# A change to a kernel

A Trainium2 kernel in Tile for eight cores. Each change is traced through the code before it is run; then its result is given, and at the end why.

## The inputs

From the reference program:

~~~python
kernel_name = 'mk_decoder_postln_d1_seqx_r8_79860c'
~~~

The reference program's inputs, by name, type and shape, before any split over the cores:

~~~text
x: bfloat16 [16, 56, 512]
ctx_4096: bfloat16 [16, 1500, 512]
L0_attn_norm_w: bfloat16 [512]
L0_attn_in_proj_w: bfloat16 [18560, 512]
L0_attn_conv_w: bfloat16 [10240, 4]
L0_attn_conv_b: bfloat16 [10240]
L0_attn_dt_bias: bfloat16 [128]
L0_attn_A_log: bfloat16 [128]
L0_attn_Dp: bfloat16 [128]
L0_attn_gnorm_w: bfloat16 [8192]
L0_attn_out_proj_w: bfloat16 [512, 8192]
L0_ffn_W_base: bfloat16 [512, 512]
L0_ffn_b_base: bfloat16 [512]
L0_ffn_W_router: bfloat16 [8, 512]
L0_ffn_lora_A: bfloat16 [8, 16, 512]
L0_ffn_lora_B: bfloat16 [8, 512, 16]
~~~

## The kernel

This version passes the check below. Parts that the changes do not touch are left out, as marked.

~~~python
from concourse import bass, mybir
from concourse.kernels.custom_comms.mesh import tile_mesh_alltoall_device
AF = mybir.ActivationFunctionType
OP = mybir.AluOpType
AX = mybir.AxisListType
ET = mybir.EngineType
bf = mybir.dt.bfloat16
f32 = mybir.dt.float32
GROUPS = [list(range(8))]
EPS = 1e-5
LNEXP = "natural_log_exp_and_others"
def input_shard_spec():
    return {}
def kernel(tc, ins, outs):
    nc = tc.nc
    V, A, G, T, SY = nc.vector, nc.scalar, nc.gpsimd, nc.tensor, nc.sync
    ins = {k: v[tuple(slice(None) for _ in v.shape)] for k, v in ins.items()}
    x = ins["x"]
    ctx = ins["ctx_4096"]
    W = ins["L0_attn_in_proj_w"]
    out = outs[0]
    with (
        tc.tile_pool(name="const", bufs=1) as cp,
        tc.tile_pool(name="work", bufs=2) as wp,
        tc.tile_pool(name="psum", bufs=8, space=bass.MemoryType.PSUM) as pp,
        tc.manual_schedule(engines={ET.PE, ET.Activation, ET.DVE, ET.Pool, ET.SP}),
    ):
        def ps(shape, dt=f32, name="ps"):
            return pp.tile(shape, dt, name=name, tag="ps")
        ones = cp.tile([128, 512], bf, name="ones")
        V.memset(ones[:], 1.0)
        ident = cp.tile([128, 128], bf, name="ident")
        G.memset(ident[:], 0.0)
        U = cp.tile([112, 112], bf, name="U")
        V.memset(U[:], 1.0)
        mCB = cp.tile([112, 112], bf, name="mCB")
        V.memset(mCB[:], 1.0)
        epsc = cp.tile([128, 1], f32, name="epsc")
        V.memset(epsc[:], EPS)
        one1 = cp.tile([1, 1], f32, name="one1")
        V.memset(one1[:], 1.0)
        nX = 6
        Xs = [cp.tile([128, 8, 60], bf, name=f"X{i}") for i in range(nX)]
# ... lines 44 to 46 left out
        def warm(n):
            for _ in range(n):
                T.matmul(junk[:], lhsT=ones[:, 0:128], rhs=ones[:], start=True, stop=True)
        warm(9)
        nw = cp.tile([128, 4], bf, name="nw")
        A.dma_start(out=nw[:], in_=ins["L0_attn_norm_w"].rearrange("(k p) -> p k", p=128))
        xT = [cp.tile([128, 4, 448], bf, name=f"xT{h}") for h in range(2)]
        xn = cp.tile([128, 4, 448], bf, name="xn")
        def load_xT(h):
            SY.dma_start_transpose(out=xT[h][:], in_=x[8 * h : 8 * h + 8].rearrange("b s d -> (b s) d"))
        load_xT(0)
        pid = nc.sync.partition_id()
        def loadT(name, row0, n):
            t = cp.tile([128, 4, n], bf, name=name)
            SY.dma_start_transpose(out=t[:], in_=W[bass.ds(row0, n), :])
            return t
        WB = loadT("WB", pid * 128 + 16384, 128)
        load_xT(1)
        Wdt = loadT("Wdt", pid * 16 + 18432, 16)
        WC = loadT("WC", pid * 128 + 17408, 128)
# ... lines 67 to 71 left out
        WoT = cp.tile([128, 8, 512], bf, name="WoT")
        SY.dma_start_transpose(out=WoT[:], in_=ins["L0_attn_out_proj_w"][:, bass.ds(pid * 1024, 1024)])
        KT = [cp.tile([128, 4, 1504], bf, name=f"KT{h}") for h in range(2)]
        KTt = [cp.tile([128, 4, 16], bf, name=f"KTt{h}") for h in range(2)]
        Mraw = cp.tile([128, 4 * 1792], bf, name="Mraw")
        M = [Mraw[0:112, q * 1792 : (q + 1) * 1792].rearrange("p (a i) -> p a i", a=16) for q in range(4)]
        VV0 = cp.tile([128, 2, 6, 512], bf, name="VV0")
        VV = [VV0[:], Mraw[:, 0:6144].rearrange("p (g c d) -> p g c d", g=2, c=6)]
        xo = cp.tile([128, 512], bf, name="xo")
        RA = cp.tile([128, 4, 144], bf, name="RA")
        WbT = cp.tile([128, 4, 512], bf, name="WbT")
        LB = cp.tile([128, 512], bf, name="LB")
# ... lines 84 to 87 left out
        SY.dma_start_transpose(out=RA[:, :, 0:128], in_=ins["L0_ffn_lora_A"].rearrange("e r d -> (e r) d"))
        SY.dma_start_transpose(out=WbT[:], in_=ins["L0_ffn_W_base"][:, :])
# ... lines 90 to 95 left out
        cw = cp.tile([128, 10, 4], bf, name="cw")
        cb = cp.tile([128, 10], bf, name="cb")
# ... lines 98 to 100 left out
        alog = cp.tile([112, 16], bf, name="alog")
        G.dma_start(out=alog[:], in_=ins["L0_attn_A_log"][bass.ds(pidg * 16, 16)].unsqueeze(0).to_broadcast([112, 16]))
        dtb = cp.tile([112, 16], bf, name="dtb")
        G.dma_start(out=dtb[:], in_=ins["L0_attn_dt_bias"][bass.ds(pidg * 16, 16)].unsqueeze(0).to_broadcast([112, 16]))
        G.dma_start(out=cw[:, 0:8, :], in_=cwd[bass.ds(pidg * 1024, 1024), :].rearrange("(k p) f -> p k f", p=128))
        diag = [cp.tile([128, 4, 128], bf, name=f"diag{j}") for j in range(10)]
        def mk_diag(eng, j):
            eng.tensor_tensor(
                out=diag[j][:],
                in0=ident[:].unsqueeze(1).to_broadcast([128, 4, 128]),
                in1=cw[:, j, :].unsqueeze(2).to_broadcast([128, 4, 128]),
                op=OP.mult,
            )
# ... lines 114 to 118 left out
        dpt = cp.tile([128, 8], bf, name="dpt")
        dps = ins["L0_attn_Dp"][bass.ds(pidg * 16, 16)].rearrange("(k two) -> two k", two=2)
        for i in range(2):
            G.dma_start(out=dpt[64 * i : 64 * i + 64, :], in_=dps[i : i + 1, :].to_broadcast([64, 8]))
        gw = cp.tile([128, 8], bf, name="gw")
        G.dma_start(out=gw[:], in_=ins["L0_attn_gnorm_w"][bass.ds(pidg * 1024, 1024)].rearrange("(k p) -> p k", p=128))
        nwf = cp.tile([128, 4], f32, name="nwf")
        cwf = cp.tile([128, 10, 4], f32, name="cwf")
        cbf = cp.tile([128, 10], f32, name="cbf")
        gwf = cp.tile([128, 8], f32, name="gwf")
        dpf = cp.tile([128, 8], f32, name="dpf")
        triX = cp.tile([112, 56, 16], bf, name="triX")
        ident2 = cp.tile([128, 128], bf, name="ident2")
        Aneg = cp.tile([112, 16], f32, name="Aneg")
        SI = cp.tile([128, 64], bf, name="SI")
        SIf = cp.tile([128, 64], f32, name="SIf")
        SW = cp.tile([128, 128], f32, name="SW")
        bb = cp.tile([1, 512], bf, name="bb")
        dt = [cp.tile([112, 4, 16], f32, name=f"dt{h}") for h in range(2)]
        rsb = [cp.tile([128, 448], f32, name=f"rsb{h}") for h in range(2)]
        L = cp.tile([112, 4, 16, 56], bf, name="L")
        send = cp.tile([128, 8, 4, 56], bf, name="send")
        recvs = [cp.tile([128, 8, 4, 56], bf, name=f"recv{h}") for h in range(2)]
        hT = xT
        s2 = cp.tile([128, 4, 448], bf, name="s2")
        am1 = [t[0:112, 2 * i : 2 * i + 2, :].rearrange("p a b -> p (a b)").rearrange("p (i a) -> p i a", a=16) for t in (xn, s2) for i in range(2)]
        def rms_scale(h):
            p = ps([128, 448])
            for d in range(4):
                T.matmul(p[:], lhsT=ones[:, 0:128], rhs=s2[:, d, :], start=d == 0, stop=d == 3)
            A.activation(out=rsb[h][:], in_=p[:], func=AF.Ln, scale=1.0 / 512, bias=epsc[:])
            A.activation(out=rsb[h][:], in_=rsb[h][:], func=AF.Exp, scale=-0.5)
        def dt_mm(src):
            p = ps([112, 4, 16])
            for q in range(4):
                for d in range(4):
                    T.matmul(p[:, q, :], lhsT=src[:, d, q * 112 : q * 112 + 112], rhs=Wdt[:, d, :], start=d == 0, stop=d == 3)
            return p
        def dts(h, p, rst=None):
            z = wp.tile([112, 4, 16], f32, name="z")
            if rst is not None:
                V.tensor_tensor(out=z[:], in0=p[:], in1=rst[:].unsqueeze(2).to_broadcast([112, 4, 16]), op=OP.mult)
                V.tensor_tensor(out=z[:], in0=z[:], in1=dtb[:].unsqueeze(1).to_broadcast([112, 4, 16]), op=OP.add)
            else:
                V.tensor_tensor(out=z[:], in0=p[:], in1=dtb[:].unsqueeze(1).to_broadcast([112, 4, 16]), op=OP.add)
            az = wp.tile([112, 4, 16], f32, name="az")
# ... lines 165 to 168 left out
            aa = wp.tile([112, 4, 16], bf, name="aa")
            V.tensor_tensor(out=aa[:], in0=dt[h][:], in1=Aneg[:].unsqueeze(1).to_broadcast([112, 4, 16]), op=OP.mult)
            return aa
        def seg(q, aa, eng, am=None):
            if am is None:
                am = wp.tile([112, 56, 16], bf, name="am")[:]
            eng.tensor_tensor(
                out=am,
                in0=aa[:, q, :].unsqueeze(1).to_broadcast([112, 56, 16]),
                in1=triX[:],
                op=OP.mult,
            )
            return am
        def seg_exp(q, am):
            for e in range(2):
                p = ps([112, 8, 56])
                T.matmul(p[:], lhsT=U[:], rhs=am.rearrange("p i a -> p a i")[:, e * 8 : e * 8 + 8, :], start=True, stop=True)
                A.activation(out=L[:, q, e * 8 : e * 8 + 8, :], in_=p[:], func=AF.Exp)
        st = {}
        xctr = [0]
        def wsel(kind):
            if kind == "B":
                return WB, 0, 8
            if kind == "C":
                return WC, 0, 9
            return Wh[kind // 2], (kind % 2) * 128, kind
        def proj(src, w, c0):
            p = ps([128, 448])
            for d in range(4):
                T.matmul(p[:], lhsT=w[:, d, c0 : c0 + 128], rhs=src[:, d, :], start=d == 0, stop=d == 3)
            return p
        def s_proj(it, raw=False):
            h, kind = it
            w, c0, j = wsel(kind)
            p = proj(xn if raw else hT[h], w, c0)
            X = Xs[xctr[0] % nX]
            xctr[0] += 1
            src = p[:].rearrange("p (b t) -> p b t", b=8)
            if raw:
                V.tensor_tensor(out=X[:, :, 4:60], in0=src, in1=rsb[0][:].rearrange("p (b t) -> p b t", b=8), op=OP.mult)
            else:
                A.copy(out=X[:, :, 4:60], in_=src)
            st[it] = {"X": X}
        def s_conv(it):
            h, kind = it
            _, _, j = wsel(kind)
            X = st[it]["X"]
            if it in DVE_CONV:
                acc = wp.tile([128, 8, 56], f32, name="acc")
# ... lines 218 to 227 left out
        def s_silu(it):
            h, kind = it
            j = wsel(kind)[2]
            hid = wp.tile([128, 448], bf, name="hid", bufs=7)
            A.activation(out=hid[:], in_=st[it].pop("pc"), func=AF.Silu, bias=cbf[:, j : j + 1])
            st[it]["hid"] = hid
        def s_gate(it):
            h, k = it
            pg = proj(hT[h], Wg[k // 2], (k % 2) * 128)
            sg = wp.tile([128, 448], bf, name="sg", bufs=6)
            A.activation(out=sg[:], in_=pg[:], func=AF.Silu)
            st[it]["sg"] = sg
        def s_tr(it):
            h, k = it
            hid = st[it]["hid"]
            pt = ps([112, 4, 128], bf)
            for q in range(4):
                T.transpose(pt[:, q, :], hid[:, q * 112 : q * 112 + 112], ident[:])
            hd = wp.tile([112, 4, 2, 64], bf, name="hd", bufs=5)
            V.tensor_tensor(
                out=hd[:],
                in0=pt[:].rearrange("p q (a b) -> p q a b", a=2),
                in1=dt[h][:, :, 2 * k : 2 * k + 2].unsqueeze(3).to_broadcast([112, 4, 2, 64]),
                op=OP.mult,
            )
            st[it]["hd"] = hd
        def s_Y(it, sq_eng=None):
            h, k = it
            s = st[it]
            py = ps([128, 448])
            for q in range(4):
                for e in range(2):
                    T.matmul(py[64 * e : 64 * e + 64, q * 112 : q * 112 + 112], lhsT=s["hd"][:, q, e, :], rhs=M[q][:, 2 * k + e, :], start=True, stop=True)
            y1 = wp.tile([128, 448], bf, name="y1")
            V.scalar_tensor_tensor(out=y1[:], in0=s["hid"][:], scalar=dpf[:, k : k + 1], in1=py[:], op0=OP.mult, op1=OP.add)
            yy = wp.tile([128, 448], bf, name="yy", bufs=11)
            V.tensor_tensor(out=yy[:], in0=y1[:], in1=s["sg"][:], op=OP.mult)
            sq = wp.tile([128, 448], bf, name="sq", bufs=3)
            (sq_eng or G).tensor_tensor(out=sq[:], in0=yy[:], in1=yy[:], op=OP.mult)
            s["yy"], s["sq"] = yy, sq
        pss = {}
        def s_ss(it):
            h, k = it
            if k == 0:
                pss[h] = ps([128, 448])
            T.matmul(pss[h][:], lhsT=ones[:, 0:128], rhs=st[it]["sq"][:], start=k == 0, stop=k == 7)
        def cbM(h):
            Bt, Ct = st[(h, "B")]["hid"], st[(h, "C")]["hid"]
            p = ps([112, 4, 112])
            cbm = wp.tile([112, 4, 112], bf, name="cbm", bufs=1)
            for q in range(4):
                T.matmul(p[:, q, :], lhsT=Bt[:, q * 112 : q * 112 + 112], rhs=Ct[:, q * 112 : q * 112 + 112], start=True, stop=True)
            V.tensor_tensor(out=cbm[:], in0=p[:], in1=mCB[:].unsqueeze(1).to_broadcast([112, 4, 112]), op=OP.mult)
            st[(h, "cbm")] = cbm
        def mkM(h, q, eng):
            cbm = st[(h, "cbm")]
            eng.tensor_tensor(
                out=M[q].rearrange("p a (b i) -> p a b i", b=2),
                in0=L[:, q].unsqueeze(2).to_broadcast([112, 16, 2, 56]),
                in1=cbm[:, q].rearrange("p (b i) -> p b i", b=2).unsqueeze(1).to_broadcast([112, 16, 2, 56]),
                op=OP.mult,
            )
        def gnorm(h):
            rs = rsb[h]
            A.activation(out=rs[:], in_=pss[h][:], func=AF.Ln, scale=1.0 / 1024, bias=epsc[:])
            A.activation(out=rs[:], in_=rs[:], func=AF.Exp, scale=-0.5)
            return rs
        def outp(h, po, oc, ks):
            for k in ks:
                T.matmul(po[:], lhsT=WoT[:, k, oc * 128 : oc * 128 + 128], rhs=st[(h, k)]["yy"][:], start=k == 0, stop=k == 7)
        def evac_out(h, po, oc, rs):
            V.tensor_tensor(
                out=send[:, :, oc, :],
                in0=po[:].rearrange("p (s t) -> p s t", s=8),
                in1=rs[:].rearrange("p (s t) -> p s t", s=8),
                op=OP.mult,
            )
        def a2a(h):
            tile_mesh_alltoall_device(
                tc,
                recvs[h][:].rearrange("p r o t -> p r (o t)"),
                send[:].rearrange("p r o t -> p r (o t)"),
                replica_groups=GROUPS,
            )
        x2b = cp.tile([128, 512], bf, name="x2b")
        x1 = cp.tile([128, 512], f32, name="x1")
        Pt = [cp.tile([128, 768], bf, name=f"P{h}") for h in range(2)]
        qTs = [cp.tile([128, 4, 64], bf, name=f"qT{h}") for h in range(2)]
        qlo = [cp.tile([128, 4, 64], bf, name=f"qlo{h}") for h in range(2)]
        jt = {}
        def ln_stats(src, n, lo=0):
            s6 = wp.tile([128, 6], f32, name="bst")
            V.bn_stats(out=s6[lo : lo + n], in_=src)
            mv = wp.tile([128, 2], f32, name="bmv")
            V.bn_aggr(out=mv[lo : lo + n], in_=s6[lo : lo + n])
            r = wp.tile([128, 1], f32, name="brs")
            A.activation(out=r[lo : lo + n], in_=mv[lo : lo + n, 1:2], func=AF.Ln, bias=epsc[lo : lo + n])
            A.activation(out=r[lo : lo + n], in_=r[lo : lo + n], func=AF.Exp, scale=-0.5)
            return mv, r
        def norm(dst, src, mv, r, n, lo=0):
            V.tensor_scalar(out=dst, in0=src, scalar1=mv[lo : lo + n, 0:1], scalar2=r[lo : lo + n], op0=OP.subtract, op1=OP.mult)
        def at_ln(h):
            r, lo = recvs[h], 64 * h
            z = ps([128, 4, 56])
            T.matmul(z[:], lhsT=ident[:], rhs=r[:, 0], start=True, stop=False)
            for d in range(4):
                T.matmul(z[:, d, :], lhsT=xo[lo : lo + 56, d * 128 : d * 128 + 128], rhs=ident2[lo : lo + 56, lo : lo + 56], start=False, stop=False, skip_group_check=True)
            for R in range(1, 8):
                T.matmul(z[:], lhsT=ident[:], rhs=r[:, R], start=False, stop=R == 7)
            zq = wp.tile([128, 4, 2, 56], bf, name="zq")
            V.tensor_copy(out=zq[:, :, 0, :], in_=z[:])
            A.activation(out=zq[:, :, 1, :], in_=z[:], func=AF.Square)
            p = ps([128, 2, 56])
            for d in range(4):
                T.matmul(p[:], lhsT=ones[:, 0:128], rhs=zq[:, d], start=d == 0, stop=d == 3)
            mean = wp.tile([128, 56], f32, name="mean")
            V.tensor_scalar(out=mean[:], in0=p[:, 0, :], scalar1=1.0 / 512, scalar2=None, op0=OP.mult)
            m2 = wp.tile([128, 56], f32, name="m2")
            V.tensor_tensor(out=m2[:], in0=mean[:], in1=mean[:], op=OP.mult)
            V.scalar_tensor_tensor(out=m2[:], in0=p[:, 1, :], scalar=1.0 / 512, in1=m2[:], op0=OP.mult, op1=OP.subtract)
            A.activation(out=m2[:], in_=m2[:], func=AF.Ln, bias=epsc[:])
            A.activation(out=m2[:], in_=m2[:], func=AF.Exp, scale=-0.5)
            dd = wp.tile([128, 4, 56], f32, name="dd")
            V.tensor_tensor(out=dd[:], in0=z[:], in1=mean[:].unsqueeze(1).to_broadcast([128, 4, 56]), op=OP.subtract)
            V.tensor_tensor(out=qTs[h][:, :, 0:56], in0=dd[:], in1=m2[:].unsqueeze(1).to_broadcast([128, 4, 56]), op=OP.mult)
            jt[h, "ln"] = dd, m2
        def at_x1(h):
            lo = 64 * h
            dd, m2 = jt[h, "ln"]
            G.tensor_tensor(out=dd[:], in0=dd[:], in1=m2[:].unsqueeze(1).to_broadcast([128, 4, 56]), op=OP.mult)
            G.tensor_tensor(out=qlo[h][:, :, 0:56], in0=dd[:], in1=qTs[h][:, :, 0:56], op=OP.subtract)
        def at_x1t(h):
            lo = 64 * h
            p = ps([128, 512])
            for d in range(4):
                for i, src in enumerate((qTs[h], qlo[h])):
                    T.matmul(p[lo : lo + 64, d * 128 : d * 128 + 128], lhsT=src[:, d, :], rhs=ident[:], start=i == 0, stop=i == 1)
            A.copy(out=x1[lo : lo + 64, :], in_=p[lo : lo + 64, :])
        CH = ((0, 384), (384, 750))
        def at_score(h):
            lo = 64 * h
            qT = qTs[h]
            S = [ps([128, b - a]) for a, b in CH]
            nmx = wp.tile([128, 2], f32, name="mx")
            for c, (a, b) in enumerate(CH):
                for d in range(4):
                    for g in range(2):
                        T.matmul(S[c][64 * g : 64 * g + 64, :], lhsT=qT[:, d, :], rhs=KT[h][:, d, g * 750 + a : g * 750 + b], start=d == 0, stop=d == 3)
                V.tensor_reduce(out=nmx[:, c : c + 1], in_=S[c][:], axis=AX.X, op=OP.max, negate=True)
            nm = wp.tile([128, 1], f32, name="nm")
            V.tensor_tensor(out=nm[:], in0=nmx[:, 0:1], in1=nmx[:, 1:2], op=OP.min)
            P = Pt[h]
            ss = wp.tile([128, 2], f32, name="ss")
            for c, (a, b) in enumerate(CH):
                A.activation(out=P[:, a:b], in_=S[c][:], func=AF.Exp, bias=nm[:], accum_out=ss[:, c : c + 1])
            pm = ps([128, 1])
            T.matmul(pm[:], lhsT=SW[:], rhs=nm[:], start=True, stop=True)
            mm = wp.tile([128, 1], f32, name="mm")
            V.scalar_tensor_tensor(out=mm[:], in0=pm[:], scalar=nm[:], in1=nm[:], op0=OP.min, op1=OP.subtract)
            f = wp.tile([128, 1], f32, name="f")
            A.activation(out=f[:], in_=mm[:], func=AF.Exp)
            jt[h] = (P, ss, f)
        def at_pv(h):
            P, ss, f = jt[h]
            lo = 64 * h
            PT = wp.tile([128, 6, 128], bf, name="PT")
            for i in range(2):
                pt = ps([128, 3, 128], bf)
                for c in range(3):
                    T.transpose(pt[:, c, :], P[:, (3 * i + c) * 128 : (3 * i + c) * 128 + 128], ident[:])
                V.tensor_copy(out=PT[:, 3 * i : 3 * i + 3], in_=pt[:])
            fs = wp.tile([128, 1], f32, name="fs")
            V.scalar_tensor_tensor(out=fs[:], in0=ss[:, 0:1], scalar=ss[:, 1:2], in1=f[:], op0=OP.add, op1=OP.mult)
            if "Z" not in jt:
                jt["Z"], jt["tot"] = ps([128, 512]), ps([128, 1])
            Z, tot = jt["Z"], jt["tot"]
            O = ps([128, 512])
            for c in range(6):
                for g in range(2):
                    T.matmul(O[64 * g : 64 * g + 64, :], lhsT=PT[:, c, 64 * g : 64 * g + 64], rhs=VV[h][:, g, c, :], start=c == 0, stop=c == 5)
                if c == 3:
                    T.matmul(tot[lo : lo + 64, :], lhsT=SIf[:], rhs=fs[:], start=True, stop=True)
            Oc = wp.tile([128, 512], bf, name="Oc")
            V.tensor_scalar(out=Oc[:, 0:256], in0=O[:, 0:256], scalar1=f[:], scalar2=None, op0=OP.mult)
            A.mul(out=Oc[:, 256:512], in_=O[:, 256:512], mul=f[:])
            T.matmul(Z[lo : lo + 64, 0:256], lhsT=SI[:], rhs=Oc[:, 0:256], start=True, stop=True)
            T.matmul(Z[lo : lo + 64, 256:512], lhsT=SI[:], rhs=Oc[:, 256:512], start=True, stop=True)
        def ffn():
            Z, tot = jt["Z"], jt["tot"]
            rS = wp.tile([128, 1], f32, name="rS")
            V.reciprocal(out=rS[:], in_=tot[:])
            z2 = wp.tile([128, 512], f32, name="z2", bufs=1)
            V.scalar_tensor_tensor(out=z2[:], in0=Z[:], scalar=rS[:], in1=x1[:], op0=OP.mult, op1=OP.add)
            mv, rr = ln_stats(z2[:], 128)
            norm(x2b[:], z2[:], mv, rr, 128)
            x2 = x1
            p = ps([128, 4, 128], bf)
            for d in range(4):
                T.transpose(p[:, d, :], x2b[:, d * 128 : d * 128 + 128], ident[:])
            xT2 = wp.tile([128, 4, 128], bf, name="x2T", bufs=1)
            V.tensor_copy(out=xT2[:], in_=p[:])
            norm(x2[:], z2[:], mv, rr, 128)
            H = ps([128, 136])
            for d in range(4):
                T.matmul(H[:], lhsT=xT2[:, d, :], rhs=RA[:, d, 0:136], start=d == 0, stop=d == 3)
            F = ps([128, 512])
            T.matmul(F[:], lhsT=ones[0:1, 0:128], rhs=bb[:], start=True, stop=False)
            for d in range(4):
                T.matmul(F[:], lhsT=xT2[:, d, :], rhs=WbT[:, d, :], start=False, stop=False)
            m8 = wp.tile([128, 8], f32, name="m8")
            V.max(out=m8[:], in_=H[:, 128:136])
            n1 = wp.tile([128, 1], f32, name="n1")
            V.tensor_scalar(out=n1[:], in0=m8[:, 0:1], scalar1=-1.0, scalar2=None, op0=OP.mult)
            e = wp.tile([128, 8], f32, name="e")
            A.activation(out=e[:], in_=H[:, 128:136], func=AF.Exp, bias=n1[:])
            we = wp.tile([128, 8], f32, name="we")
            den = wp.tile([128, 1], f32, name="den")
            V.scalar_tensor_tensor(out=we[:], in0=H[:, 128:136], scalar=m8[:, 1:2], in1=e[:], op0=OP.is_ge, op1=OP.mult, accum_out=den[:])
            V.reciprocal(out=den[:], in_=den[:])
            V.tensor_scalar(out=we[:], in0=we[:], scalar1=den[:], scalar2=2.0, op0=OP.mult, op1=OP.mult)
            hw = wp.tile([128, 8, 16], bf, name="hw")
            V.tensor_tensor(out=hw[:], in0=H[:, 0:128].rearrange("p (e r) -> p e r", e=8), in1=we[:].unsqueeze(2).to_broadcast([128, 8, 16]), op=OP.mult)
            pw = ps([128, 128], bf)
            T.transpose(pw[:], hw[:].rearrange("p e r -> p (e r)"), ident[:])
            hwT = wp.tile([128, 128], bf, name="hwT")
            V.tensor_copy(out=hwT[:], in_=pw[:])
            T.matmul(F[:], lhsT=hwT[:], rhs=LB[:], start=False, stop=True)
            z3 = z2
            V.tensor_tensor(out=z3[:], in0=F[:], in1=x2[:], op=OP.add)
            mv, rr = ln_stats(z3[:], 128)
            fin = wp.tile([128, 2, 256], bf, name="fin", bufs=1)
            ev = VV0[:].rearrange("p g c d -> p (g c d)")
            every = [ev[:, j * 2048 : j * 2048 + 2048].rearrange("p (r c) -> p r c", r=8) for j in range(2)]
            with tc.collective(replica_groups=GROUPS, shared_outs=every, sems=2) as cc:
                for j in range(2):
                    norm(fin[:, j], z3[:, j * 256 : j * 256 + 256], mv, rr, 128)
                    cc.remote_dma_broadcast_einops(every[j], fin[:, j], remote_sem=cc.sems[j], repeat="R p c -> S p R c")
                for j in range(2):
                    cc.wait_inc(cc.sems[j], 16, acquire=[every[j]])
            for j in range(2):
                for h in range(2):
                    (SY if h == 0 else A).dma_start(out=out[8 * h : 8 * h + 8, :, j * 256 : j * 256 + 256].rearrange("r s d -> s r d"), in_=every[j][64 * h : 64 * h + 56])
        def late_loads():
            for h in range(2):
                G.tensor_copy(out=KT[h][:, :, 1488:1500], in_=KTt[h][:, :, 4:16])
        def load_v(h, eng, p):
            G.memset(VV[h][96:128, :, 5, :], 0.0)
            srcg = ctx[bass.ds(p + 8 * h, 1)].rearrange("o s d -> (o s) d")
            for g in range(2):
                s = srcg[750 * g : 750 * g + 640, :]
                eng.dma_start(out=VV[h][:, g, 0:5, :], in_=s.rearrange("(c p) d -> p c d", p=128))
                eng.dma_start(out=VV[h][0:110, g, 5, :], in_=srcg[750 * g + 640 : 750 * g + 750, :])
        def load_xo(h):
            SY.dma_start(out=xo[64 * h : 64 * h + 56, :], in_=x[bass.ds(pid + 8 * h, 1)].rearrange("o s d -> (o s) d"))
        wr = cp.tile([8, 512], bf, name="wr")
        lbn = cp.tile([128, 4, 8, 16], bf, name="lbn")
        def load_ffn():
            SY.dma_start(out=wr[:], in_=ins["L0_ffn_W_router"][:, :])
            for oc in range(4):
                SY.dma_start(out=lbn[:, oc], in_=ins["L0_ffn_lora_B"][:, oc * 128 : oc * 128 + 128, :].rearrange("e p r -> p e r"))
            SY.dma_start(out=bb[:], in_=ins["L0_ffn_b_base"].unsqueeze(0))
        def ffn_weights():
            p = ps([128, 4, 8], bf)
            for d in range(4):
                T.transpose(p[:, d, :], wr[:, d * 128 : d * 128 + 128], ident[0:8, 0:8])
            V.tensor_copy(out=RA[:, :, 128:136], in_=p[:])
            p = ps([128, 512], bf)
            for oc in range(4):
                T.transpose(p[:, oc * 128 : oc * 128 + 128], lbn[:, oc].rearrange("p e r -> p (e r)"), ident[:])
            V.tensor_copy(out=LB[:], in_=p[:])
            V.tensor_tensor(out=SI[:], in0=ident[:, 0:64], in1=ident[:, 64:128], op=OP.add)
            V.tensor_tensor(out=ident2[:], in0=ident[:], in1=ident[:], op=OP.add)
            V.tensor_copy(out=SIf[:], in_=SI[:])
            V.tensor_copy(out=SW[:, 0:64], in_=ident[:, 64:128])
            V.tensor_copy(out=SW[:, 64:128], in_=ident[:, 0:64])
        DVE_CONV = {(0, 4), (1, "B"), (0, 6), (1, 1), (1, 3), (1, 5)}
        A.preload_act_table_set(LNEXP)
        V.tensor_copy(out=nwf[:], in_=nw[:])
        tri = wp.tile([112, 56], bf, name="tri", bufs=1)
        V.tensor_tensor(out=tri[:], in0=mCB[:, 0:56], in1=mCB[:, 56:112], op=OP.add)
        V.tensor_copy(out=triX[:], in_=tri[:].unsqueeze(2).to_broadcast([112, 56, 16]))
        xsc = lambda dst, h, d: V.tensor_scalar(out=dst[:, d, :], in0=xT[h][:, d, :], scalar1=nwf[:, d : d + 1], scalar2=None, op0=OP.mult)
        A.activation(out=s2[:, 0:2], in_=xT[0][:, 0:2], func=AF.Square)
        V.tensor_tensor(out=s2[:, 2:4], in0=xT[0][:, 2:4], in1=xT[0][:, 2:4], op=OP.mult)
        for d in range(4):
            xsc(xn, 0, d)
        def rs_tok(h):
            pr = ps([112, 4])
            for q in range(4):
                T.matmul(pr[:, q : q + 1], lhsT=rsb[h][0:1, q * 112 : q * 112 + 112], rhs=one1[:], start=True, stop=True)
            rst = wp.tile([112, 4], f32, name="rst")
            V.tensor_copy(out=rst[:], in_=pr[:])
            return rst
        warm(1)
        rms_scale(0)
        A.activation(out=Aneg[:], in_=alog[:], func=AF.Exp)
        s_proj((0, "B"), True)
        V.tensor_scalar(out=Aneg[:], in0=Aneg[:], scalar1=-1.0, scalar2=None, op0=OP.mult)
        A.activation(out=s2[:], in_=xT[1][:], func=AF.Square)
# ... lines 527 to 548 left out
        V.tensor_copy(out=cbf[:], in_=cb[:])
# ... lines 550 to 558 left out
        for q in range(4):
            seg(q, aa1, G, am1[q])
        load_v(0, SY, pid)
        load_xo(0)
        load_xo(1)
# ... lines 564 to 566 left out
        V.tensor_copy(out=cwf[:], in_=cw[:])
        V.tensor_copy(out=dpf[:], in_=dpt[:])
        seq = [(0, k) for k in range(6)] + [(1, "B"), (1, "C"), (0, 6), (0, 7)] + [(1, k) for k in range(8)]
        n = len(seq)
        at = lambda i: seq[i] if 0 <= i < n else None
        isk = lambda i: 0 <= i < n and isinstance(seq[i][1], int)
        ysched = {i + 3: [i] for i in range(n)}
        pos = {}
        i01 = seq.index((0, 7))
        i10 = seq.index((1, 0))
        for i in range(1, n + 6):
            if i == 2:
                for d in range(4):
                    V.scalar_tensor_tensor(out=hT[1][:, d, :], in0=xT[1][:, d, :], scalar=nwf[:, d : d + 1], in1=rsb[1][:], op0=OP.mult, op1=OP.mult)
            if i == 3:
                V.tensor_copy(out=gwf[:], in_=gw[:])
                for k in range(8):
                    V.tensor_scalar(out=WoT[:, k, :], in0=WoT[:, k, :], scalar1=gwf[:, k : k + 1], scalar2=None, op0=OP.mult)
            if i == i01 + 4:
                ffn_weights()
# ... lines 587 to 589 left out
            if i == i01 + 2:
                A.preload_act_table_set(LNEXP)
                s_tr((0, 7))
                for q in range(2):
                    seg_exp(q, am1[q])
# ... lines 595 to 598 left out
                for q in range(4):
                    mkM(1, q, V)
                s_ss((0, 4))
                s_ss((0, 5))
                s_proj(seq[i])
                s_conv(seq[i - 1])
                for oc in range(4):
                    pos[oc] = ps([128, 448])
                    outp(0, pos[oc], oc, range(7))
                    if oc == 0:
                        s_ss((0, 6))
                        s_ss((0, 7))
                        rs0 = gnorm(0)
                s_silu(seq[i - 1])
                s_gate(seq[i - 1])
                for oc in range(4):
                    outp(0, pos[oc], oc, [7])
                    evac_out(0, pos[oc], oc, rs0)
                a2a(0)
                continue
            if at(i):
                s_proj(seq[i])
# ... lines 621 to 628 left out
            if isk(i - 2) and i != i01 + 2:
                s_tr(seq[i - 2])
            if isk(i - 1):
                s_gate(seq[i - 1])
            if at(i - 1) in DVE_CONV:
                s_silu(seq[i - 1])
            for y in ysched.get(i, []):
                if isk(y) and y != i01:
                    s_Y(seq[y], V if seq[y][1] == 7 else None)
            if isk(i - 5) and (seq[i - 5][0] == 1 or seq[i - 5][1] < 4):
                s_ss(seq[i - 5])
            if i == n + 2:
                load_v(1, SY, pid)
                for oc in range(4):
                    pos[oc] = ps([128, 448])
                    outp(1, pos[oc], oc, range(7))
        A.preload_act_table_set(LNEXP)
        rs1 = gnorm(1)
        for oc in range(4):
            outp(1, pos[oc], oc, [7])
            evac_out(1, pos[oc], oc, rs1)
        a2a(1)
        at_ln(0)
        at_x1(0)
        at_score(0)
        at_x1t(0)
        at_pv(0)
        at_ln(1)
        at_x1(1)
        at_score(1)
        at_x1t(1)
        at_pv(1)
        ffn()
~~~

## The check

Each version is built for the chip and then run in the instruction-level simulator with its race detector on. The run must end, and the outputs must be finite and agree with the reference within bounds. A version can fail by a data race, a semaphore race, a deadlock, NaN or inf, wrong values, a read of memory that it has not written, or a refusal by the build. The simulator fills memory that was never written with NaN and refuses most reads of bytes that still belong to an earlier tile. Tile gives a tile its slot at its first write; tiles of one tag take their slots in the order in which the code first writes them, while other ready work may be reordered; a deadlock over slots is found when the kernel is built.

## Change 1, to the kernel above

~~~diff
--- before.py
+++ after.py
@@ -1,5 +1,4 @@
 from concourse import bass, mybir
-from concourse.kernels.custom_comms.mesh import tile_mesh_alltoall_device
 AF = mybir.ActivationFunctionType
 OP = mybir.AluOpType
 AX = mybir.AxisListType
@@ -137,8 +136,8 @@
         dt = [cp.tile([112, 4, 16], f32, name=f"dt{h}") for h in range(2)]
         rsb = [cp.tile([128, 448], f32, name=f"rsb{h}") for h in range(2)]
         L = cp.tile([112, 4, 16, 56], bf, name="L")
-        send = cp.tile([128, 8, 4, 56], bf, name="send")
-        recvs = [cp.tile([128, 8, 4, 56], bf, name=f"recv{h}") for h in range(2)]
+        send = [cp.tile([128, 8, 2, 56], bf, name=f"send{j}") for j in range(2)]
+        recvs = [[cp.tile([128, 8, 2, 56], bf, name=f"recv{h}{j}") for j in range(2)] for h in range(2)]
         hT = xT
         s2 = cp.tile([128, 4, 448], bf, name="s2")
         am1 = [t[0:112, 2 * i : 2 * i + 2, :].rearrange("p a b -> p (a b)").rearrange("p (i a) -> p i a", a=16) for t in (xn, s2) for i in range(2)]
@@ -295,62 +294,63 @@
         def outp(h, po, oc, ks):
             for k in ks:
                 T.matmul(po[:], lhsT=WoT[:, k, oc * 128 : oc * 128 + 128], rhs=st[(h, k)]["yy"][:], start=k == 0, stop=k == 7)
-        def evac_out(h, po, oc, rs):
-            V.tensor_tensor(
-                out=send[:, :, oc, :],
+        def evac_out(h, po, oc, rs, eng):
+            eng.tensor_tensor(
+                out=send[oc // 2][:, :, oc % 2, :],
                 in0=po[:].rearrange("p (s t) -> p s t", s=8),
                 in1=rs[:].rearrange("p (s t) -> p s t", s=8),
                 op=OP.mult,
             )
-        def a2a(h):
-            tile_mesh_alltoall_device(
-                tc,
-                recvs[h][:].rearrange("p r o t -> p r (o t)"),
-                send[:].rearrange("p r o t -> p r (o t)"),
-                replica_groups=GROUPS,
-            )
+        def out_a2a(h, pos, rs, engs):
+            flat = lambda t: t[:].rearrange("p r o t -> p r (o t)")
+            with tc.collective(replica_groups=GROUPS, shared_outs=[flat(t) for t in recvs[h]], sems=2) as cc:
+                for oc in range(4):
+                    outp(h, pos[oc], oc, [7])
+                    evac_out(h, pos[oc], oc, rs, engs[oc])
+                    if oc % 2:
+                        j = oc // 2
+                        cc.remote_dma_broadcast_einops(flat(recvs[h][j]), flat(send[j]), remote_sem=cc.sems[j], rearrange="R P S F -> S P R F")
+                for j in range(2):
+                    cc.wait_inc(cc.sems[j], 16, acquire=[flat(recvs[h][j])])
         x2b = cp.tile([128, 512], bf, name="x2b")
         x1 = cp.tile([128, 512], f32, name="x1")
         Pt = [cp.tile([128, 768], bf, name=f"P{h}") for h in range(2)]
         qTs = [cp.tile([128, 4, 64], bf, name=f"qT{h}") for h in range(2)]
         qlo = [cp.tile([128, 4, 64], bf, name=f"qlo{h}") for h in range(2)]
         jt = {}
-        def ln_stats(src, n, lo=0):
-            s6 = wp.tile([128, 6], f32, name="bst")
-            V.bn_stats(out=s6[lo : lo + n], in_=src)
-            mv = wp.tile([128, 2], f32, name="bmv")
-            V.bn_aggr(out=mv[lo : lo + n], in_=s6[lo : lo + n])
-            r = wp.tile([128, 1], f32, name="brs")
-            A.activation(out=r[lo : lo + n], in_=mv[lo : lo + n, 1:2], func=AF.Ln, bias=epsc[lo : lo + n])
-            A.activation(out=r[lo : lo + n], in_=r[lo : lo + n], func=AF.Exp, scale=-0.5)
-            return mv, r
         def norm(dst, src, mv, r, n, lo=0):
             V.tensor_scalar(out=dst, in0=src, scalar1=mv[lo : lo + n, 0:1], scalar2=r[lo : lo + n], op0=OP.subtract, op1=OP.mult)
-        def at_ln(h):
-            r, lo = recvs[h], 64 * h
+        def at_ln_a(h):
+            lo = 64 * h
             z = ps([128, 4, 56])
-            T.matmul(z[:], lhsT=ident[:], rhs=r[:, 0], start=True, stop=False)
-            for d in range(4):
-                T.matmul(z[:, d, :], lhsT=xo[lo : lo + 56, d * 128 : d * 128 + 128], rhs=ident2[lo : lo + 56, lo : lo + 56], start=False, stop=False, skip_group_check=True)
-            for R in range(1, 8):
-                T.matmul(z[:], lhsT=ident[:], rhs=r[:, R], start=False, stop=R == 7)
-            zq = wp.tile([128, 4, 2, 56], bf, name="zq")
-            V.tensor_copy(out=zq[:, :, 0, :], in_=z[:])
-            A.activation(out=zq[:, :, 1, :], in_=z[:], func=AF.Square)
+            zb = wp.tile([128, 4, 56], bf, name="zb", bufs=1)
+            zs = wp.tile([128, 4, 56], bf, name="zs", bufs=1)
+            for j in range(2):
+                r = recvs[h][j]
+                for R in range(8):
+                    T.matmul(z[:, 2 * j : 2 * j + 2, :], lhsT=ident[:], rhs=r[:, R], start=R == 0, stop=R == 7)
+                    if R == 0:
+                        for d in (2 * j, 2 * j + 1):
+                            T.matmul(z[:, d, :], lhsT=xo[lo : lo + 56, d * 128 : d * 128 + 128], rhs=ident2[lo : lo + 56, lo : lo + 56], start=False, stop=False, skip_group_check=True)
+            V.tensor_copy(out=zb[:], in_=z[:])
+            V.tensor_tensor(out=zs[:], in0=zb[:], in1=zb[:], op=OP.mult)
             p = ps([128, 2, 56])
-            for d in range(4):
-                T.matmul(p[:], lhsT=ones[:, 0:128], rhs=zq[:, d], start=d == 0, stop=d == 3)
+            for i, src in enumerate((zb, zs)):
+                for d in range(4):
+                    T.matmul(p[:, i, :], lhsT=ones[:, 0:128], rhs=src[:, d], start=d == 0, stop=d == 3)
             mean = wp.tile([128, 56], f32, name="mean")
             V.tensor_scalar(out=mean[:], in0=p[:, 0, :], scalar1=1.0 / 512, scalar2=None, op0=OP.mult)
             m2 = wp.tile([128, 56], f32, name="m2")
             V.tensor_tensor(out=m2[:], in0=mean[:], in1=mean[:], op=OP.mult)
             V.scalar_tensor_tensor(out=m2[:], in0=p[:, 1, :], scalar=1.0 / 512, in1=m2[:], op0=OP.mult, op1=OP.subtract)
+            dd = wp.tile([128, 4, 56], f32, name="dd")
+            V.tensor_tensor(out=dd[:], in0=z[:], in1=mean[:].unsqueeze(1).to_broadcast([128, 4, 56]), op=OP.subtract)
+            jt[h, "ln"] = dd, m2
+        def at_ln_b(h):
+            dd, m2 = jt[h, "ln"]
             A.activation(out=m2[:], in_=m2[:], func=AF.Ln, bias=epsc[:])
             A.activation(out=m2[:], in_=m2[:], func=AF.Exp, scale=-0.5)
-            dd = wp.tile([128, 4, 56], f32, name="dd")
-            V.tensor_tensor(out=dd[:], in0=z[:], in1=mean[:].unsqueeze(1).to_broadcast([128, 4, 56]), op=OP.subtract)
             V.tensor_tensor(out=qTs[h][:, :, 0:56], in0=dd[:], in1=m2[:].unsqueeze(1).to_broadcast([128, 4, 56]), op=OP.mult)
-            jt[h, "ln"] = dd, m2
         def at_x1(h):
             lo = 64 * h
             dd, m2 = jt[h, "ln"]
@@ -363,16 +363,19 @@
                 for i, src in enumerate((qTs[h], qlo[h])):
                     T.matmul(p[lo : lo + 64, d * 128 : d * 128 + 128], lhsT=src[:, d, :], rhs=ident[:], start=i == 0, stop=i == 1)
             A.copy(out=x1[lo : lo + 64, :], in_=p[lo : lo + 64, :])
-        CH = ((0, 384), (384, 750))
-        def at_score(h):
-            lo = 64 * h
+        CH = ((0, 512), (512, 750))
+        def at_score_mm(h):
             qT = qTs[h]
             S = [ps([128, b - a]) for a, b in CH]
-            nmx = wp.tile([128, 2], f32, name="mx")
             for c, (a, b) in enumerate(CH):
                 for d in range(4):
                     for g in range(2):
                         T.matmul(S[c][64 * g : 64 * g + 64, :], lhsT=qT[:, d, :], rhs=KT[h][:, d, g * 750 + a : g * 750 + b], start=d == 0, stop=d == 3)
+            jt[h, "S"] = S
+        def at_softmax(h):
+            S = jt[h, "S"]
+            nmx = wp.tile([128, 2], f32, name="mx")
+            for c in range(2):
                 V.tensor_reduce(out=nmx[:, c : c + 1], in_=S[c][:], axis=AX.X, op=OP.max, negate=True)
             nm = wp.tile([128, 1], f32, name="nm")
             V.tensor_tensor(out=nm[:], in0=nmx[:, 0:1], in1=nmx[:, 1:2], op=OP.min)
@@ -380,6 +383,9 @@
             ss = wp.tile([128, 2], f32, name="ss")
             for c, (a, b) in enumerate(CH):
                 A.activation(out=P[:, a:b], in_=S[c][:], func=AF.Exp, bias=nm[:], accum_out=ss[:, c : c + 1])
+            jt[h] = (P, ss, nm)
+        def at_f(h):
+            P, ss, nm = jt[h]
             pm = ps([128, 1])
             T.matmul(pm[:], lhsT=SW[:], rhs=nm[:], start=True, stop=True)
             mm = wp.tile([128, 1], f32, name="mm")
@@ -391,49 +397,63 @@
             P, ss, f = jt[h]
             lo = 64 * h
             PT = wp.tile([128, 6, 128], bf, name="PT")
-            for i in range(2):
-                pt = ps([128, 3, 128], bf)
-                for c in range(3):
-                    T.transpose(pt[:, c, :], P[:, (3 * i + c) * 128 : (3 * i + c) * 128 + 128], ident[:])
-                V.tensor_copy(out=PT[:, 3 * i : 3 * i + 3], in_=pt[:])
+            for a, b in ((0, 4), (4, 6)):
+                pt = ps([128, b - a, 128], bf)
+                for c in range(a, b):
+                    T.transpose(pt[:, c - a, :], P[:, c * 128 : c * 128 + 128], ident[:])
+                V.tensor_copy(out=PT[:, a:b], in_=pt[:])
             fs = wp.tile([128, 1], f32, name="fs")
             V.scalar_tensor_tensor(out=fs[:], in0=ss[:, 0:1], scalar=ss[:, 1:2], in1=f[:], op0=OP.add, op1=OP.mult)
             if "Z" not in jt:
-                jt["Z"], jt["tot"] = ps([128, 512]), ps([128, 1])
+                jt["Z"], jt["tot"] = [ps([128, 256]) for _ in range(2)], ps([128, 1])
             Z, tot = jt["Z"], jt["tot"]
-            O = ps([128, 512])
-            for c in range(6):
-                for g in range(2):
-                    T.matmul(O[64 * g : 64 * g + 64, :], lhsT=PT[:, c, 64 * g : 64 * g + 64], rhs=VV[h][:, g, c, :], start=c == 0, stop=c == 5)
-                if c == 3:
+            Oc = [wp.tile([128, 256], bf, name=f"Oc{j}") for j in range(2)]
+            for j in range(2):
+                O = ps([128, 256])
+                for c in range(6):
+                    for g in range(2):
+                        T.matmul(O[64 * g : 64 * g + 64, :], lhsT=PT[:, c, 64 * g : 64 * g + 64], rhs=VV[h][:, g, c, j * 256 : j * 256 + 256], start=c == 0, stop=c == 5)
+                if j == 0:
+                    A.mul(out=Oc[j][:], in_=O[:], mul=f[:])
                     T.matmul(tot[lo : lo + 64, :], lhsT=SIf[:], rhs=fs[:], start=True, stop=True)
-            Oc = wp.tile([128, 512], bf, name="Oc")
-            V.tensor_scalar(out=Oc[:, 0:256], in0=O[:, 0:256], scalar1=f[:], scalar2=None, op0=OP.mult)
-            A.mul(out=Oc[:, 256:512], in_=O[:, 256:512], mul=f[:])
-            T.matmul(Z[lo : lo + 64, 0:256], lhsT=SI[:], rhs=Oc[:, 0:256], start=True, stop=True)
-            T.matmul(Z[lo : lo + 64, 256:512], lhsT=SI[:], rhs=Oc[:, 256:512], start=True, stop=True)
+                else:
+                    V.tensor_scalar(out=Oc[j][:], in0=O[:], scalar1=f[:], scalar2=None, op0=OP.mult)
+            for j in range(2):
+                T.matmul(Z[j][lo : lo + 64, :], lhsT=SI[:], rhs=Oc[j][:], start=True, stop=True)
+        def rstd(mv):
+            r = wp.tile([128, 1], f32, name="brs")
+            A.activation(out=r[:], in_=mv[:, 1:2], func=AF.Ln, bias=epsc[:])
+            A.activation(out=r[:], in_=r[:], func=AF.Exp, scale=-0.5)
+            return r
         def ffn():
             Z, tot = jt["Z"], jt["tot"]
+            H2 = [slice(0, 256), slice(256, 512)]
             rS = wp.tile([128, 1], f32, name="rS")
             V.reciprocal(out=rS[:], in_=tot[:])
             z2 = wp.tile([128, 512], f32, name="z2", bufs=1)
-            V.scalar_tensor_tensor(out=z2[:], in0=Z[:], scalar=rS[:], in1=x1[:], op0=OP.mult, op1=OP.add)
-            mv, rr = ln_stats(z2[:], 128)
-            norm(x2b[:], z2[:], mv, rr, 128)
+            s6 = wp.tile([128, 2, 6], f32, name="bst")
+            mv = wp.tile([128, 2], f32, name="bmv")
+            for j in range(2):
+                V.scalar_tensor_tensor(out=z2[:, H2[j]], in0=Z[j][:], scalar=rS[:], in1=x1[:, H2[j]], op0=OP.mult, op1=OP.add)
+                V.bn_stats(out=s6[:, j], in_=z2[:, H2[j]])
+            V.bn_aggr(out=mv[:], in_=s6[:])
+            rr = rstd(mv)
+            xT2 = [wp.tile([128, 2, 128], bf, name=f"x2T{j}", bufs=1) for j in range(2)]
+            for j in range(2):
+                norm(x2b[:, H2[j]], z2[:, H2[j]], mv, rr, 128)
+                p = ps([128, 2, 128], bf)
+                for d in range(2):
+                    T.transpose(p[:, d, :], x2b[:, (2 * j + d) * 128 : (2 * j + d) * 128 + 128], ident[:])
+                (A.copy if j == 0 else V.tensor_copy)(out=xT2[j][:], in_=p[:])
             x2 = x1
-            p = ps([128, 4, 128], bf)
-            for d in range(4):
-                T.transpose(p[:, d, :], x2b[:, d * 128 : d * 128 + 128], ident[:])
-            xT2 = wp.tile([128, 4, 128], bf, name="x2T", bufs=1)
-            V.tensor_copy(out=xT2[:], in_=p[:])
             norm(x2[:], z2[:], mv, rr, 128)
             H = ps([128, 136])
             for d in range(4):
-                T.matmul(H[:], lhsT=xT2[:, d, :], rhs=RA[:, d, 0:136], start=d == 0, stop=d == 3)
+                T.matmul(H[:], lhsT=xT2[d // 2][:, d % 2, :], rhs=RA[:, d, 0:136], start=d == 0, stop=d == 3)
             F = ps([128, 512])
             T.matmul(F[:], lhsT=ones[0:1, 0:128], rhs=bb[:], start=True, stop=False)
             for d in range(4):
-                T.matmul(F[:], lhsT=xT2[:, d, :], rhs=WbT[:, d, :], start=False, stop=False)
+                T.matmul(F[:], lhsT=xT2[d // 2][:, d % 2, :], rhs=WbT[:, d, :], start=False, stop=d == 3)
             m8 = wp.tile([128, 8], f32, name="m8")
             V.max(out=m8[:], in_=H[:, 128:136])
             n1 = wp.tile([128, 1], f32, name="n1")
@@ -443,24 +463,31 @@
             we = wp.tile([128, 8], f32, name="we")
             den = wp.tile([128, 1], f32, name="den")
             V.scalar_tensor_tensor(out=we[:], in0=H[:, 128:136], scalar=m8[:, 1:2], in1=e[:], op0=OP.is_ge, op1=OP.mult, accum_out=den[:])
-            V.reciprocal(out=den[:], in_=den[:])
-            V.tensor_scalar(out=we[:], in0=we[:], scalar1=den[:], scalar2=2.0, op0=OP.mult, op1=OP.mult)
             hw = wp.tile([128, 8, 16], bf, name="hw")
             V.tensor_tensor(out=hw[:], in0=H[:, 0:128].rearrange("p (e r) -> p e r", e=8), in1=we[:].unsqueeze(2).to_broadcast([128, 8, 16]), op=OP.mult)
+            V.reciprocal(out=den[:], in_=den[:])
             pw = ps([128, 128], bf)
             T.transpose(pw[:], hw[:].rearrange("p e r -> p (e r)"), ident[:])
             hwT = wp.tile([128, 128], bf, name="hwT")
-            V.tensor_copy(out=hwT[:], in_=pw[:])
-            T.matmul(F[:], lhsT=hwT[:], rhs=LB[:], start=False, stop=True)
+            A.copy(out=hwT[:], in_=pw[:])
+            V.tensor_tensor(out=x2[:], in0=F[:], in1=x2[:], op=OP.add)
             z3 = z2
-            V.tensor_tensor(out=z3[:], in0=F[:], in1=x2[:], op=OP.add)
-            mv, rr = ln_stats(z3[:], 128)
+            FL = [ps([128, 256]) for _ in range(2)]
+            s6 = wp.tile([128, 2, 6], f32, name="bst")
+            mv = wp.tile([128, 2], f32, name="bmv")
+            for j in range(2):
+                T.matmul(FL[j][:], lhsT=hwT[:], rhs=LB[:, H2[j]], start=True, stop=True)
+            for j in range(2):
+                V.scalar_tensor_tensor(out=z3[:, H2[j]], in0=FL[j][:], scalar=den[:], in1=x2[:, H2[j]], op0=OP.mult, op1=OP.add)
+                V.bn_stats(out=s6[:, j], in_=z3[:, H2[j]])
+            V.bn_aggr(out=mv[:], in_=s6[:])
+            rr = rstd(mv)
             fin = wp.tile([128, 2, 256], bf, name="fin", bufs=1)
             ev = VV0[:].rearrange("p g c d -> p (g c d)")
             every = [ev[:, j * 2048 : j * 2048 + 2048].rearrange("p (r c) -> p r c", r=8) for j in range(2)]
             with tc.collective(replica_groups=GROUPS, shared_outs=every, sems=2) as cc:
                 for j in range(2):
-                    norm(fin[:, j], z3[:, j * 256 : j * 256 + 256], mv, rr, 128)
+                    norm(fin[:, j], z3[:, H2[j]], mv, rr, 128)
                     cc.remote_dma_broadcast_einops(every[j], fin[:, j], remote_sem=cc.sems[j], repeat="R p c -> S p R c")
                 for j in range(2):
                     cc.wait_inc(cc.sems[j], 16, acquire=[every[j]])
@@ -494,7 +521,7 @@
             p = ps([128, 512], bf)
             for oc in range(4):
                 T.transpose(p[:, oc * 128 : oc * 128 + 128], lbn[:, oc].rearrange("p e r -> p (e r)"), ident[:])
-            V.tensor_copy(out=LB[:], in_=p[:])
+            V.tensor_scalar(out=LB[:], in0=p[:], scalar1=2.0, scalar2=None, op0=OP.mult)
             V.tensor_tensor(out=SI[:], in0=ident[:, 0:64], in1=ident[:, 64:128], op=OP.add)
             V.tensor_tensor(out=ident2[:], in0=ident[:], in1=ident[:], op=OP.add)
             V.tensor_copy(out=SIf[:], in_=SI[:])
@@ -574,7 +601,7 @@
         pos = {}
         i01 = seq.index((0, 7))
         i10 = seq.index((1, 0))
-        for i in range(1, n + 6):
+        for i in range(1, n + 1):
             if i == 2:
                 for d in range(4):
                     V.scalar_tensor_tensor(out=hT[1][:, d, :], in0=xT[1][:, d, :], scalar=nwf[:, d : d + 1], in1=rsb[1][:], op0=OP.mult, op1=OP.mult)
@@ -611,10 +638,7 @@
                         rs0 = gnorm(0)
                 s_silu(seq[i - 1])
                 s_gate(seq[i - 1])
-                for oc in range(4):
-                    outp(0, pos[oc], oc, [7])
-                    evac_out(0, pos[oc], oc, rs0)
-                a2a(0)
+                out_a2a(0, pos, rs0, [V] * 4)
                 continue
             if at(i):
                 s_proj(seq[i])
@@ -637,25 +661,36 @@
                     s_Y(seq[y], V if seq[y][1] == 7 else None)
             if isk(i - 5) and (seq[i - 5][0] == 1 or seq[i - 5][1] < 4):
                 s_ss(seq[i - 5])
-            if i == n + 2:
-                load_v(1, SY, pid)
-                for oc in range(4):
-                    pos[oc] = ps([128, 448])
-                    outp(1, pos[oc], oc, range(7))
+            if i == n - 2:
+                at_ln_a(0)
         A.preload_act_table_set(LNEXP)
-        rs1 = gnorm(1)
+        at_ln_b(0)
+        s_tr((1, 7))
+        s_Y((1, 6))
+        s_ss((1, 4))
+        at_score_mm(0)
+        s_Y((1, 7), V)
+        at_x1(0)
+        load_v(1, SY, pid)
+        s_ss((1, 5))
+        s_ss((1, 6))
         for oc in range(4):
-            outp(1, pos[oc], oc, [7])
-            evac_out(1, pos[oc], oc, rs1)
-        a2a(1)
-        at_ln(0)
-        at_x1(0)
-        at_score(0)
+            pos[oc] = ps([128, 448])
+            outp(1, pos[oc], oc, range(7))
+            if oc == 1:
+                s_ss((1, 7))
+                rs1 = gnorm(1)
+        at_softmax(0)
+        out_a2a(1, pos, rs1, [V] * 4)
         at_x1t(0)
+        at_f(0)
         at_pv(0)
-        at_ln(1)
+        at_ln_a(1)
+        at_ln_b(1)
         at_x1(1)
-        at_score(1)
+        at_score_mm(1)
+        at_softmax(1)
+        at_f(1)
         at_x1t(1)
         at_pv(1)
         ffn()
~~~

### Trace

1. Hunks in order.
 - The `tile_mesh_alltoall_device` import goes.
 - `send` and `recvs` split into halves of `[128, 8, 2, 56]`.
 - `a2a` becomes `out_a2a`, a `tc.collective` with two semaphores around the last `outp`, the evacuation and the sends.
 - `ln_stats` goes, and `at_ln` splits into `at_ln_a` and `at_ln_b` with `zb` and `zs`.
 - `CH` becomes 512 + 238. `at_score` splits into `at_score_mm`, `at_softmax` and `at_f`.
 - `at_pv` uses two `Z`, two `O` and two `Oc`.
 - `ffn` is halved by columns, and the lora term moves to `FL`.
 - `LB` is doubled.
 - The loop ends at `n`, with the tail written out by hand.

2. `send` and `recvs`. Old bytes per partition are 8*4*56*2 = 3584 per tile; the new halves are 1792 each, so the total is equal. `zq` (two buffers of 896) is replaced by `zb` + `zs` (448 each). `Oc` and `x2T` keep their totals. Space does not grow noticeably.

3. `out_a2a` indices. `evac_out` writes `send[oc // 2][:, :, oc % 2, :]`: oc=0 and 1 fill `send[0]`, 2 and 3 fill `send[1]`. The broadcast for j is issued at oc=1 and oc=3, after both its halves are written. Flattened, both sides are `[128, 8, 112]`. `"R P S F -> S P R F"` sends slot S of source R to core S at slot R, which is the all-to-all that `recvs[h][j][:, R]` is later read as. The operand `engs[oc]` is always V, which may read PSUM.

4. Does `wait_inc(cc.sems[j], 16, ...)` match? Each core gets eight pieces on `sems[j]`, one from each R, itself included. The final gather in `ffn` also has eight sources per core and waits 16 on one semaphore per half. The number of contributions is the same, and each half has its own semaphore, so half 1 cannot satisfy half 0's wait. The increment per piece is inside the builder; the Trainium skill does not say.

5. Can `send[j]` be overwritten for h=1 while the h=0 DMA still reads it? `evac_out(1, ...)` comes after the loop. The source is passed as a tile access to `remote_dma_broadcast_einops`, and Tile records reads and writes per tile and generates the semaphores. The receive wait alone would not prove that the local send had finished reading, so this rests on that tracking. The receive buffers are distinct per h and j and are written only once.

6. Is there a cross-core cycle? Every core issues both sends before either wait inside the collective. The `outp(..., [7])` matmuls inside it depend on `WoT` and `yy` of k=7, neither of which needs that collective's arrival. PE and V work inside the context waits on nothing received in it. No cycle appears.

7. `at_ln_a` and the accumulation bits. `z` is `[128, 4, 56]` f32, 896 bytes, one bank. j=0: R=0 has `start=True` on columns 0..111, then d=0,1 add `xo`, then R=1..7 accumulate. Only then does j=1 start, on columns 112..223. Does that second start destroy half 0? It clears bits over the whole bank, not data, and no j=0 matmul follows. PE keeps program order under the manual schedule, and matmuls complete in order. The sum survives.

8. `p` `[128, 2, 56]`: i=0 runs four matmuls to the end, then i=1 starts in other columns. The same rule closes it. The two sums are of `zb` and `zb*zb`. The mean already came from a bf16 copy; the square now uses the rounded value, a small change against 512 terms. `dd` still uses f32 `z`. `ident2` comes from `ffn_weights` at i = 9+4 = 13, before i = 16; `xo` is loaded before the loop.

9. Loop truncation. `n` = 18, `i01` = 9. The last trip, i=18, does `s_tr(seq[16])` = (1,6), `s_gate(seq[17])` = (1,7), `s_Y(seq[15])` = (1,5), `s_ss(seq[13])` = (1,3). Still owed: `s_tr((1,7))`, `s_Y` of 6 and 7, `s_ss` of 4..7. The tail has each exactly once, with ss order 4, 5, 6, 7, so `stop=k == 7` falls last. Lines 587-589 and 621-628 are left out; whether `late_loads` hangs on some i above 18 cannot be seen.

10. `sq` has three buffers. At i=18: (1,3), (1,4), (1,5) are live, then ss(1,3) frees one. `s_Y((1,6))` makes 4, 5, 6; ss(1,4) frees one; `s_Y((1,7))` makes 5, 6, 7. There are exactly three slots, with each release issued ahead. No slot cycle.

11. PSUM slots, eight. At i=16 `pss[1]` lives since i=15, plus `z`, `p` and transients. In the tail: `pss[1]` 1, `S` 2, `py` transient, then `pos` 4: seven live. `gnorm(1)` at oc=1 frees `pss[1]`, and `at_softmax(0)` frees `S`. If `junk` stayed live the total would be eight, still enough. In `at_pv`: `Z` 2 + `tot` 1, with `pt` 2 and `O` 2, is seven. In half 1, `Z` and `tot` persist (3) beside `S` (2), `pm` or `p`, then `pt` and `O`. `ffn` frees `Z` and `tot` after `z2`; `H`, `F`, `pw`, `FL` x2 fit.

12. `load_v(1, ...)` writes `Mraw`, the bytes of `M`. Its last reader is `s_Y((1,7), V)`, now issued before it, and both views are of one tile, so the memset and DMAs each wait for the reads of `M` whose bytes they overwrite. `VV[1]` is read later in `at_pv(1)`.

13. Softmax. `S[0]` is 512 f32, exactly one bank. `KT` reads reach 750+750 = 1500. `P` is written 0..749; columns 750..767 are as they were, their writer being outside the printed lines. `jt[h]` holds `nm` until `at_f` replaces it with `f`; `at_f` precedes `at_pv` for both halves. `nm` has two buffers, enough for both halves.

14. `at_pv` groups. Each `O` is its own tile; g=0 and g=1 occupy different quadrants. `Z[j]` for lo=0 and lo=64 also lies in different quadrants, so the second half's start leaves the first's data and bits. `tot` likewise.

15. `ffn` algebra. Old: hw uses 2*we/den, and F gathers everything. New: hw uses unnormalised `we`, `LB` carries the 2, and `FL` is scaled by 1/`den` with `x2` = F + x2 added. These are equal. `den` is at least 1, because the maximum contributes exp(0). `F` now stops at d=3 before V reads it. Each VectorE instruction has one PSUM tensor input. The `bn_aggr` input is `[128, 2, 6]` from two equal counts of 256, so the aggregate is the 512-wide statistic.

16. Activation tables: `at_ln_a` uses no ScalarE; `at_ln_b`, `gnorm(1)` and the exps come after `preload_act_table_set(LNEXP)`, and the last Silu is at i=18. The in-place `dd` update in `at_x1` follows V's read of it for `qTs` as a tracked WAR.

17. Weighing. No printed line yields a fault. The riskiest new access is the second use of `send[j]` under the new collective, closed by Tile's tracking of the source named in `flat(send[j])`; the z bank's second start is closed by `start=R == 0` coming after the first half's `stop=R == 7`. The residual doubt is the builder's treatment of the rearranged remote DMA and the hidden loop lines. The forecast is a pass.

Verdict before the run: it passes the check (chance of passing: 75 in 100).

### Result

The version passed the check.

## Why change 1 passed

A near version read memory that it had not written, or went out of bounds:

~~~text
concourse.bass_interp.WorkerFailure: Worker process crashed during simulation: 1 (exit code 1), 2 (exit code 1), 3 (exit code 1), 4 (exit code 1), 5 (exit code 1), 6 (exit code 1), 7 (exit code 1), 8 (exit code 1)
Worker 1 raised RuntimeError: Attempt to read data for sbuf tensor qT0_254 (id: 88) accessed memory that's uninitialized
(The other workers' errors are in this exception's `raised`, and on stderr.)
~~~

From that version to this one:

~~~diff
--- before.py
+++ after.py
@@ -664,5 +664,4 @@
             if i == n - 2:
                 at_ln_a(0)
-                at_x1(0)
         A.preload_act_table_set(LNEXP)
         at_ln_b(0)
@@ -672,4 +671,5 @@
         at_score_mm(0)
         s_Y((1, 7), V)
+        at_x1(0)
         load_v(1, SY, pid)
         s_ss((1, 5))
~~~

The place most easily broken is the split of the old LayerNorm into `at_ln_a` and `at_ln_b`. `at_x1` subtracts `qTs[h][:, :, 0:56]`, and the only printed writer of those columns is the last line of `at_ln_b`, `V.tensor_tensor(out=qTs[h][:, :, 0:56], ...)`. `at_x1` also overwrites `dd` in place with `dd` times `m2`, so `at_ln_b` must first turn `m2` from variance into its inverse root and read the unscaled `dd`.

In this version `at_ln_b(0)` is the first call after the preload, and `at_x1(0)` stands after `s_Y((1, 7), V)`; Tile orders the Pool read behind the recorded write.

The near version called `at_x1(0)` directly after `at_ln_a(0)` at `if i == n - 2:`. No write of `qT0` columns 0 to 55 had been traced yet, so no dependency could hold the read back. Its message names `qT0_254` as uninitialized. It names no instruction, but the Pool subtract is the only line of the moved call that reads `qTs`. In that order `dd` is also scaled by the raw variance, but the run stopped before any value was compared. The rule that decides comes from the check and the message: an ordinary compute instruction's read of never-written memory, such as this subtract's, is refused.

On a chip. No chip run of this version is shown, and a pass in the simulator leaves that open.

The trace in hindsight. The forecast was right. Step 16 came nearest to the cause: it placed the in-place `dd` update after the V read for `qTs`. It did not state that `at_x1` also reads `qTs`, nor that `at_ln_b(0)` must be called before it, and step 17 named `send[j]` and the `z` bank as riskiest instead. The recount holds: `n` = 18, `i01` = 9, eight pushes of 2 meet the 16, and in the tail at most three `sq` tiles are live. Step 9 left `late_loads` to unseen lines and step 13 left `P` columns 750 to 767 to an unseen writer. Step 4 leaned on the builder, and step 5 on Tile's tracking of `send[j]`. The pass settles these doubts for the simulator only.

To carry over. When one function is split in two and a consumer call is moved, check for each buffer the consumer reads or overwrites in place which half writes or last reads it, and that this half is called first.
